# A change to a kernel

A Trainium2 kernel in Tile for eight cores. Each change is traced through the code before it is run; then its result is given, and at the end why.

## The inputs

From the reference program:

~~~python
kernel_name = 'mk_rec_standalone_d1_rec_r8_39ea29'
_drawn_inputs = setup_float32
def setup_float32(seed: int=0):
    np.random.seed(seed)
    _w = jnp.asarray
    def _rec_inputs():
        import jax
        import jax.numpy as jnp
        _rk = jax.random.key(0)
        r_features = jax.random.uniform(jax.random.fold_in(_rk, 1), (512, 2, 5128), jnp.float32, 0.0, 1)
        r_stm = 0.00782532 + 1.00527 * jax.random.normal(jax.random.fold_in(_rk, 2), (512, 2, 1), jnp.float32)
        return (r_features, r_stm)
    r_features, r_stm = _rec_inputs()
    def _L0_rec_setup():
        import jax, jax.numpy as jnp
        import numpy as np
        B, P, NUM_FEATURES, M = (512, 2, 5128, 512)
        key = jax.random.key(0)
        ks = jax.random.split(key, 8)
        return {'features': jax.random.uniform(ks[0], (B, P, NUM_FEATURES), dtype=jnp.float32), 'stm': jax.random.normal(ks[1], (B, P, 1), dtype=jnp.float32), 'W_ft': jax.random.normal(ks[2], (M, NUM_FEATURES), dtype=jnp.float32) * 0.01, 'b_ft': jax.random.normal(ks[3], (M,), dtype=jnp.float32) * 0.01, 'W1': jax.random.normal(ks[4], (32, 2 * M), dtype=jnp.float32) * 0.05, 'b1': jax.random.normal(ks[5], (32,), dtype=jnp.float32) * 0.05, 'W2': jax.random.normal(ks[6], (1, 32), dtype=jnp.float32) * 0.1, 'b2': jax.random.normal(ks[7], (1,), dtype=jnp.float32) * 0.1}
    _L0_rec_all = _L0_rec_setup()
    _L0_rec_in = {k: v for k, v in _L0_rec_all.items() if k in ('W_ft', 'b_ft', 'W1', 'b1', 'W2', 'b2')}
    del _L0_rec_all
    return {'r_features': r_features, 'r_stm': r_stm, 'L0_rec_W_ft': _L0_rec_in['W_ft'], 'L0_rec_b_ft': _L0_rec_in['b_ft'], 'L0_rec_W1': _L0_rec_in['W1'], 'L0_rec_b1': _L0_rec_in['b1'], 'L0_rec_W2': _L0_rec_in['W2'], 'L0_rec_b2': _L0_rec_in['b2']}
def setup_float32(seed=0):
    import zlib
    import numpy as np
    out = dict(_drawn_inputs(seed))
    spreads = {}
    factors = {'L0_rec_b_ft': 2.8}
    for name, (base, spread) in spreads.items():
        noise = np.random.default_rng([zlib.crc32(name.encode()), seed]).standard_normal(out[name].shape)
        drawn = base * np.exp(spread * noise) if base else spread * noise
        out[name] = jnp.asarray(drawn.astype(out[name].dtype))
    for name, factor in factors.items():
        out[name] = (out[name] * factor).astype(out[name].dtype)
    return out
def setup_inputs():
    return {k: jnp.asarray(v).astype(jnp.bfloat16) for k, v in setup_float32(0).items()}
~~~

## The kernel

This version passes the check below.

~~~python
from concourse import bass, mybir
from concourse.libnrt import (
    PhysicalAddress,
    get_dma_mask_from_physical,
    logical_to_physical_core_id,
)
from concourse.masks import make_identity
CHIP = 8
NODE = 128
AX = ("core_a", "core_b", "hbm")
KT = 5
FS = 641
PAIRS = [("A", 4), ("B", 6), ("C", 2)]
STEP = {2 * _j + _s: (_n, _q, _s) for _j, (_n, _q) in enumerate(PAIRS) for _s in range(2)}
STEP[6] = ("s", 1, 0)
def input_shard_spec():
    return {
        "L0_rec_W_ft": (None, AX),
        "r_stm": (AX, None, None),
    }
def _mask(src, dst, n):
    free = get_dma_mask_from_physical(src, dst)
    eng = [e for e in range(16) if free >> e & 1][:n]
    return sum(1 << e for e in eng), len(eng)
def kernel(tc, ins, outs):
    nc = tc.nc
    bf = mybir.dt.bfloat16
    f32 = mybir.dt.float32
    A = mybir.AluOpType
    ET = mybir.EngineType
    RELU = mybir.ActivationFunctionType.Relu
    COPY = mybir.ActivationFunctionType.Copy
    X, W = ins["r_features"], ins["L0_rec_W_ft"]
    Xr = X[:, :, :].rearrange("b p f -> (b p) f")
    out = outs[0]
    with (
        tc.sbuf_pool(name="s", bufs=1) as pool,
        tc.psum_pool(name="ring", bufs=4) as ring,
        tc.psum_pool(name="pone", bufs=1) as pone,
    ):
        wn = pool.tile([128, 4, FS], bf, name="wn")
        xn = [pool.tile([128, 640], bf, name=f"xn{s}") for s in range(2)]
        xp = {n: pool.tile([128, 8, 160], bf, name=f"xp{n}") for n in "BC"}
        xb = pool.tile([128, 4, 160], bf, name="xb")
        xo = pool.tile([128, 640], bf, name="xo")
        wt = pool.tile([128, KT, 512], bf, name="wt")
        xtc = pool.tile([128, KT, 256], bf, name="xtc")
        xt = {i: pool.tile([128, KT, 128], bf, name=f"xt{i}") for i in (0, 1, 2, 3, 6, 7)}
        xt |= {4 + s: xtc[:, :, 128 * s : 128 * s + 128] for s in range(2)}
        part = [pool.tile([128, 512], bf, name=f"part{s}") for s in range(6)]
        part += [pool.tile([128, 256], bf, name=f"part6{h}") for h in range(2)]
        recv = {f"{n}{j}": pool.tile([128, 512], bf, name=f"recv{n}{j}") for n, _ in PAIRS for j in range(2)}
        recv |= {f"s{h}": pool.tile([128, 256], bf, name=f"recvs{h}") for h in range(2)}
        slots = list(recv)
        sums = {n: pool.tile([128, 512], bf, name=f"sum{n}") for n in ("A", "B", "AB", "AC", "all")}
        ident = pool.tile([128, 128], bf, name="ident")
        diag = pool.tile([128, 128], bf, name="diag")
        junk = pool.tile([128, 512], bf, name="junk")
        xlt = pool.tile([9, 128], bf, name="xlt")
        stm_b = pool.tile([9, 128], bf, name="stm_b")
        xl9 = pool.tile([9, 128], bf, name="xl9")
        wl9 = pool.tile([9, 512], bf, name="wl9")
        wlr = pool.tile([1, 512], bf, name="wlr")
        stm_c = pool.tile([128, 1], bf, name="stm_c")
        stm_f = pool.tile([128, 1], f32, name="stm_f")
        w1n = pool.tile([128, 8, 32], bf, name="w1n")
        w1t = pool.tile([128, 8, 32], bf, name="w1t")
        b1r = pool.tile([1, 32], bf, name="b1r")
        b2r = pool.tile([1, 1], bf, name="b2r")
        w2c = pool.tile([32, 1], bf, name="w2c")
        ones = pool.tile([1, 64], bf, name="ones")
        warm = pool.tile([1, 64], bf, name="warm")
        l1 = [pool.tile([128, 128], bf, name=f"l1{h}") for h in range(4)]
        l2 = pool.tile([32, 64], bf, name="l2")
        res = pool.tile([1, 64], bf, name="res")
        clip = pool.tile([128, 128], f32, name="clip")
        one_c = pool.tile([128, 1], f32, name="one_c")
        gat = pool.tile([1, 8, 64], bf, name="gat")
        bank = [pone.tile([128, 512], f32, name=f"bank{h}") for h in range(4)]
        red = [t[:, 0:128] for t in bank]
        with (
            tc.manual_schedule(engines={ET.PE, ET.DVE, ET.Activation, ET.SP, ET.Pool}),
            tc.collective(
                replica_groups=[list(range(8))],
                shared_outs=[r[:] for r in recv.values()] + [gat[:], wl9[0:8, :]],
                sems=7,
            ) as cc,
        ):
            nc.vector.memset(xlt[:], 1.0)
            make_identity(nc, ident[:])
            def xor(p, s):
                return (p | s) - (p & s)
            def load_w(mb, eng):
                eng.dma_start(out=wn[:, mb, :], in_=W[128 * mb : 128 * mb + 128, :])
            load_w(0, nc.scalar)
            load_w(1, nc.scalar)
            pid = nc.sync.partition_id()
            f0 = pid * FS
            pair = ((pid + 4) & 6) * 128
            def load_a(s):
                nc.sync.dma_start(out=xn[s][:], in_=Xr[bass.ds(pair + 128 * s, 128), bass.ds(f0, 640)])
            load_a(0)
            load_w(2, nc.sync)
            load_w(3, nc.sync)
            load_a(1)
            def quarters(dst, row, n):
                for i in range(4):
                    nc.sync.dma_start(
                        out=dst[32 * i : 32 * i + 32],
                        in_=Xr[bass.ds(row, n), bass.ds(f0 + 160 * i, 160)].rearrange("(j b) c -> b j c", b=32),
                    )
            for n, q in PAIRS[1:]:
                quarters(xp[n], xor(pid & 6, q) * 128, 256)
            quarters(xb, xor(pid, 1) * 128, 128)
            nc.sync.dma_start(out=xo[:], in_=Xr[bass.ds(pid * 128, 128), bass.ds(f0, 640)])
            stm = ins["r_stm"][:, :, :].rearrange("b p o -> (b p o)")
            nc.gpsimd.dma_start(out=wlr[:], in_=W[:, 640:641].rearrange("m o -> o m"))
            nc.gpsimd.dma_start(out=stm_c[:], in_=stm.unsqueeze(1))
            nc.gpsimd.dma_start(out=stm_b[:], in_=stm.unsqueeze(0).to_broadcast([9, 128]))
            w1v = ins["L0_rec_W1"][:, :].rearrange("n (c i a) -> i n c a", i=4, a=32)
            for i in range(4):
                nc.sync.dma_start(out=w1n[32 * i : 32 * i + 32], in_=w1v[i])
            nc.sync.dma_start(
                out=xlt[0:8, :], in_=Xr[bass.ds(pid * 128, 128), 640 : 8 * FS : FS].rearrange("n r -> r n")
            )
            nc.sync.dma_start(out=wl9[8:9, :], in_=ins["L0_rec_b_ft"][:].unsqueeze(0))
            nc.sync.dma_start(out=b1r[:], in_=ins["L0_rec_b1"][:].unsqueeze(0))
            nc.sync.dma_start(out=b2r[:], in_=ins["L0_rec_b2"][:].unsqueeze(0))
            nc.sync.dma_start(out=w2c[:], in_=ins["L0_rec_W2"][:, :].rearrange("o k -> k o"))
            nc.vector.memset(junk[:], 0.0)
            nc.vector.memset(ones[:], 1.0)
            nc.vector.memset(one_c[:], 1.0)
            nc.vector.memset(gat[:], 0.0)
            nc.scalar.copy(warm[:], ones[:])
            idle = ring.tile([128, 512], f32, name="acc")
            for w in (512, 512, 512, 512, 256):
                nc.tensor.matmul(idle[:, 0:w], lhsT=junk[:, 0:128], rhs=junk[:, 0:w], start=True, stop=True)
            def transposes(src, dst, spec):
                v = src[:, 0:640].rearrange("p (c k) -> p k c", k=KT)
                for t, ks, copy in spec:
                    t = t[:].bitcast(bf)[:, 0 : 128 * len(ks)].rearrange("p (k c) -> p k c", c=128)
                    for k in ks:
                        nc.tensor.transpose(t[:, k - ks[0], :], v[:, k], ident[:])
                    copy(dst[:, ks[0] : ks[-1] + 1, :], t)
            def wcols(mb):
                return wt[:, :, 128 * mb : 128 * mb + 128]
            def dve_xpose(dst, src):
                v = src.rearrange("p j (a k) -> p k j a", k=KT)
                for k in range(KT):
                    nc.vector.transpose(dst[:, k, :], v[:, k])
            def acc():
                return ring.tile([128, 512], f32, name="acc")
            def mm(a, i, lo=0, hi=512):
                for k in range(KT):
                    nc.tensor.matmul(a, lhsT=xt[i][:, k, :], rhs=wt[:, k, lo:hi], start=k == 0, stop=k == KT - 1)
            def into_red(src, lo, dg, mb, last=False):
                nc.tensor.matmul(
                    red[mb], lhsT=src[:, lo : lo + 128], rhs=dg, start=False, stop=last, skip_group_check=True
                )
            sem = {n: cc.sems[{"A": 0, "B": 6, "C": 1 + (n == "C1")}.get(n[0], 3 + (n == "s1"))] for n in slots}
            cnt = {}
            def send(steps):
                for arm in tc.SwitchCoreId([ET.Pool], n=2 * NODE):
                    par = arm.node_id_4 & 1
                    rank = arm.logical % CHIP
                    base = arm.logical % NODE - rank
                    src = arm.pa.phys % NODE
                    for i in steps:
                        n, q, s = STEP[min(i, 6)]
                        if n == "s":
                            to, slot = rank ^ 1, f"s{i - 6}"
                        else:
                            to, slot = ((rank & 6) ^ q) + s, f"{n}{rank & 1}"
                        dst = logical_to_physical_core_id(base + to, par, trn_type="TRN2")
                        pa = PhysicalAddress.from_phys(dst)
                        mask, cnt[slot] = _mask(src, dst, 8 if q & 4 else 16)
                        cc.remote_dma(
                            recv[slot][:], part[i][:], remote_sem=sem[slot],
                            pid=pa.pnc, routing_id=pa.rid, dma_engine_mask=mask,
                        )
            def arrived(*names):
                cc.wait_inc(sem[names[0]], sum(cnt[n] for n in names), acquire=[recv[n][:] for n in names])
            def add(dst, x, y):
                nc.vector.tensor_tensor(dst[:], x[:], y[:], op=A.add)
            vcopy, scopy = nc.vector.tensor_copy, nc.scalar.copy
            lo, hi, full = range(0, 2), range(2, 5), range(0, 5)
            transposes(wn[:, 0, :], wcols(0), [(bank[0], full, vcopy)])
            transposes(wn[:, 1, :], wcols(1), [(bank[1], full, scopy)])
            transposes(xn[0], xt[0], [(bank[3], lo, scopy), (bank[2], hi, vcopy)])
            transposes(wn[:, 2, :], wcols(2), [(bank[0], full, vcopy)])
            transposes(wn[:, 3, :], wcols(3), [(bank[1], lo, scopy), (bank[3], hi, vcopy)])
            a = acc()
            mm(a[:, 0:256], 0, 0, 256)
            transposes(xn[1], xt[1], [(bank[2], lo, scopy), (bank[0], hi, vcopy)])
            mm(a[:, 256:512], 0, 256, 512)
            nc.scalar.copy(part[0][:], a[:])
            cc.remote_dma_broadcast_einops(
                wl9[0:8, :], wlr[:], remote_sem=cc.sems[0], repeat="R p f -> S (R p) f"
            )
            nc.scalar.copy(stm_f[:], stm_c[:])
            nc.scalar.activation(diag[:], ident[:], COPY, scale=stm_f[:, 0:1])
            for i in (2, 3):
                dve_xpose(xt[i], xp["B"][:, 4 * i - 8 : 4 * i - 4, :])
            dve_xpose(xtc, xp["C"][:])
            for i in range(1, 4):
                a = acc()
                mm(a[:], i)
                nc.scalar.copy(part[i][:], a[:])
            dve_xpose(xt[6], xb[:])
            for i in range(4, 6):
                a = acc()
                mm(a[:], i)
                nc.scalar.copy(part[i][:], a[:])
            v = xo[:].rearrange("p (c k) -> p k c", k=KT)
            for k in range(KT):
                t = bank[k // 4][:, 128 * (k % 4) : 128 * (k % 4) + 128]
                nc.tensor.matmul(t, lhsT=v[:, k], rhs=diag[:], start=True, stop=True)
            scopy(xt[7][:, 0:4, :], bank[0][:].rearrange("p (k c) -> p k c", c=128))
            scopy(xt[7][:, 4, :], bank[1][:, 0:128])
            for h in range(2):
                a = acc()
                mm(a[:, 0:256], 6, 256 * h, 256 * h + 256)
                nc.scalar.copy(part[6 + h][:], a[:, 0:256])
            send(range(8))
            first = ("A0", "A1")
            cc.wait_inc(
                sem["A0"], 16 + sum(cnt[n] for n in first), acquire=[recv[n][:] for n in first] + [wl9[0:8, :]]
            )
            arrived("B0", "B1")
            for n in ("C0", "C1", "s0", "s1"):
                arrived(n)
            add(sums["A"], recv["A0"], recv["A1"])
            add(sums["B"], recv["B0"], recv["B1"])
            add(sums["AB"], sums["A"], sums["B"])
            nc.vector.tensor_tensor(xl9[:], xlt[:], stm_b[:], op=A.mult)
            nc.vector.transpose(w1t[:].rearrange("p c n -> p (c n)"), w1n[:].rearrange("p c n -> p (c n)"))
            for mb in range(4):
                for k in range(KT):
                    nc.tensor.matmul(
                        red[mb], lhsT=wt[:, k, 128 * mb : 128 * mb + 128],
                        rhs=xt[7][:, k, :],
                        start=k == 0, stop=False, skip_group_check=True,
                    )
            add(sums["AC"], sums["AB"], recv["C0"])
            add(sums["all"], sums["AC"], recv["C1"])
            for mb in range(4):
                into_red(wl9, 128 * mb, xl9[:], mb)
            ps2 = acc()[0:32, 0:64]
            ps3 = acc()[0:1, 0:64]
            for mb in range(4):
                into_red(recv[f"s{mb // 2}"], 128 * (mb % 2), diag[:], mb)
            for mb in range(4):
                into_red(sums["all"], 128 * mb, diag[:], mb, True)
                if mb == 1:
                    nc.scalar.activation(clip[:], red[mb], RELU, bias=one_c[:], scale=-1.0)
                    nc.scalar.activation(l1[mb][:], clip[:], RELU, bias=one_c[:], scale=-1.0)
                else:
                    nc.vector.tensor_scalar(l1[mb][:], red[mb], 0.0, 1.0, op0=A.max, op1=A.min)
            nc.tensor.matmul(ps2, lhsT=b1r[:], rhs=ones[:], start=True, stop=False)
            nc.tensor.matmul(ps3, lhsT=b2r[:], rhs=ones[:], start=True, stop=False)
            for mb in range(4):
                for p in range(2):
                    nc.tensor.matmul(
                        ps2, lhsT=w1t[:, 4 * p + mb, :], rhs=l1[mb][:, p::2],
                        start=False, stop=(mb == 3 and p == 1),
                    )
            nc.vector.tensor_scalar(l2[:], ps2, 0.0, 1.0, op0=A.max, op1=A.min)
            nc.tensor.matmul(ps3, lhsT=w2c[:], rhs=l2[:], start=False, stop=True)
            nc.vector.tensor_copy(res[:], ps3)
            for arm in tc.SwitchCoreId([ET.Pool], n=2 * NODE):
                par = arm.node_id_4 & 1
                rank = arm.logical % CHIP
                base = arm.logical % NODE - rank
                dst = logical_to_physical_core_id(base, par, trn_type="TRN2")
                pa = PhysicalAddress.from_phys(dst)
                mask, n = _mask(arm.pa.phys % NODE, dst, 16)
                mask &= -mask
                cc.remote_dma(
                    gat[:, rank, :], res[:], remote_sem=cc.sems[5],
                    pid=pa.pnc, routing_id=pa.rid, dma_engine_mask=mask,
                )
            for arm in tc.SwitchCoreId([ET.Pool], n=2 * NODE):
                if arm.logical % CHIP == 0:
                    cc.wait_inc(cc.sems[5], 8, acquire=[gat[:]])
        nc.sync.dma_start(out=out[:, :].rearrange("(x n) o -> x (n o)", x=1), in_=gat[:].rearrange("p r n -> p (r n)"))
~~~

## The check

Each version is built for the chip and then run in the instruction-level simulator with its race detector on. The run must end, and the outputs must be finite and agree with the reference within bounds. A version can fail by a data race, a semaphore race, a deadlock, NaN or inf, wrong values, a read of memory that it has not written, or a refusal by the build. The simulator fills memory that was never written with NaN and refuses most reads of bytes that still belong to an earlier tile. Tile gives a tile its slot at its first write; tiles of one tag take their slots in the order in which the code first writes them, while other ready work may be reordered; a deadlock over slots is found when the kernel is built.

## Change 1, to the kernel above

~~~diff
--- before.py
+++ after.py
@@ -58,8 +58,8 @@
         junk = pool.tile([128, 512], bf, name="junk")
         xlt = pool.tile([9, 128], bf, name="xlt")
         stm_b = pool.tile([9, 128], bf, name="stm_b")
-        xl9 = pool.tile([9, 128], bf, name="xl9")
-        wl9 = pool.tile([9, 512], bf, name="wl9")
+        xl9 = pool.tile([128, 128], bf, name="xl9")
+        wl9 = pool.tile([128, 512], bf, name="wl9")
         wlr = pool.tile([1, 512], bf, name="wlr")
         stm_c = pool.tile([128, 1], bf, name="stm_c")
         stm_f = pool.tile([128, 1], f32, name="stm_f")
@@ -87,21 +87,28 @@
             ) as cc,
         ):
             nc.vector.memset(xlt[:], 1.0)
+            nc.vector.memset(wl9[32:64, :], 0.0)
+            nc.vector.memset(wl9[64:128, :], 0.0)
+            nc.vector.memset(junk[:], 0.0)
+            nc.vector.memset(xl9[:], 0.0)
             make_identity(nc, ident[:])
             def xor(p, s):
                 return (p | s) - (p & s)
             def load_w(mb, eng):
                 eng.dma_start(out=wn[:, mb, :], in_=W[128 * mb : 128 * mb + 128, :])
-            load_w(0, nc.scalar)
-            load_w(1, nc.scalar)
+            load_w(0, nc.sync)
+            load_w(1, nc.sync)
             pid = nc.sync.partition_id()
             f0 = pid * FS
-            pair = ((pid + 4) & 6) * 128
+            pid2 = nc.scalar.partition_id()
+            pair = ((pid2 + 4) & 6) * 128
             def load_a(s):
-                nc.sync.dma_start(out=xn[s][:], in_=Xr[bass.ds(pair + 128 * s, 128), bass.ds(f0, 640)])
+                nc.scalar.dma_start(
+                    out=xn[s][:], in_=Xr[bass.ds(pair + 128 * s, 128), bass.ds(pid2 * FS, 640)]
+                )
             load_a(0)
-            load_w(2, nc.sync)
-            load_w(3, nc.sync)
+            load_w(2, nc.scalar)
+            load_w(3, nc.scalar)
             load_a(1)
             def quarters(dst, row, n):
                 for i in range(4):
@@ -115,19 +122,19 @@
             nc.sync.dma_start(out=xo[:], in_=Xr[bass.ds(pid * 128, 128), bass.ds(f0, 640)])
             stm = ins["r_stm"][:, :, :].rearrange("b p o -> (b p o)")
             nc.gpsimd.dma_start(out=wlr[:], in_=W[:, 640:641].rearrange("m o -> o m"))
+            nc.gpsimd.dma_start(out=wl9[9:32, :], in_=junk[9:32, :])
             nc.gpsimd.dma_start(out=stm_c[:], in_=stm.unsqueeze(1))
             nc.gpsimd.dma_start(out=stm_b[:], in_=stm.unsqueeze(0).to_broadcast([9, 128]))
+            nc.sync.dma_start(
+                out=xlt[0:8, :], in_=Xr[bass.ds(pid * 128, 128), 640 : 8 * FS : FS].rearrange("n r -> r n")
+            )
             w1v = ins["L0_rec_W1"][:, :].rearrange("n (c i a) -> i n c a", i=4, a=32)
             for i in range(4):
                 nc.sync.dma_start(out=w1n[32 * i : 32 * i + 32], in_=w1v[i])
-            nc.sync.dma_start(
-                out=xlt[0:8, :], in_=Xr[bass.ds(pid * 128, 128), 640 : 8 * FS : FS].rearrange("n r -> r n")
-            )
             nc.sync.dma_start(out=wl9[8:9, :], in_=ins["L0_rec_b_ft"][:].unsqueeze(0))
             nc.sync.dma_start(out=b1r[:], in_=ins["L0_rec_b1"][:].unsqueeze(0))
             nc.sync.dma_start(out=b2r[:], in_=ins["L0_rec_b2"][:].unsqueeze(0))
             nc.sync.dma_start(out=w2c[:], in_=ins["L0_rec_W2"][:, :].rearrange("o k -> k o"))
-            nc.vector.memset(junk[:], 0.0)
             nc.vector.memset(ones[:], 1.0)
             nc.vector.memset(one_c[:], 1.0)
             nc.vector.memset(gat[:], 0.0)
@@ -232,7 +239,7 @@
             add(sums["A"], recv["A0"], recv["A1"])
             add(sums["B"], recv["B0"], recv["B1"])
             add(sums["AB"], sums["A"], sums["B"])
-            nc.vector.tensor_tensor(xl9[:], xlt[:], stm_b[:], op=A.mult)
+            nc.vector.tensor_tensor(xl9[0:9, :], xlt[:], stm_b[:], op=A.mult)
             nc.vector.transpose(w1t[:].rearrange("p c n -> p (c n)"), w1n[:].rearrange("p c n -> p (c n)"))
             for mb in range(4):
                 for k in range(KT):
@@ -242,27 +249,29 @@
                         start=k == 0, stop=False, skip_group_check=True,
                     )
             add(sums["AC"], sums["AB"], recv["C0"])
-            add(sums["all"], sums["AC"], recv["C1"])
+            for h in range(2):
+                c = slice(256 * h, 256 * h + 256)
+                nc.vector.tensor_tensor(sums["all"][:, c], sums["AC"][:, c], recv[f"s{h}"][:], op=A.add)
             for mb in range(4):
                 into_red(wl9, 128 * mb, xl9[:], mb)
             ps2 = acc()[0:32, 0:64]
             ps3 = acc()[0:1, 0:64]
             for mb in range(4):
-                into_red(recv[f"s{mb // 2}"], 128 * (mb % 2), diag[:], mb)
+                into_red(recv["C1"], 128 * mb, diag[:], mb)
             for mb in range(4):
                 into_red(sums["all"], 128 * mb, diag[:], mb, True)
-                if mb == 1:
+                if mb == 0:
                     nc.scalar.activation(clip[:], red[mb], RELU, bias=one_c[:], scale=-1.0)
                     nc.scalar.activation(l1[mb][:], clip[:], RELU, bias=one_c[:], scale=-1.0)
                 else:
                     nc.vector.tensor_scalar(l1[mb][:], red[mb], 0.0, 1.0, op0=A.max, op1=A.min)
             nc.tensor.matmul(ps2, lhsT=b1r[:], rhs=ones[:], start=True, stop=False)
             nc.tensor.matmul(ps3, lhsT=b2r[:], rhs=ones[:], start=True, stop=False)
-            for mb in range(4):
+            for mb in (1, 2, 3, 0):
                 for p in range(2):
                     nc.tensor.matmul(
                         ps2, lhsT=w1t[:, 4 * p + mb, :], rhs=l1[mb][:, p::2],
-                        start=False, stop=(mb == 3 and p == 1),
+                        start=False, stop=(mb == 0 and p == 1),
                     )
             nc.vector.tensor_scalar(l2[:], ps2, 0.0, 1.0, op0=A.max, op1=A.min)
             nc.tensor.matmul(ps3, lhsT=w2c[:], rhs=l2[:], start=False, stop=True)
~~~

### Trace

1. Hunks in the diff's order.
- `xl9` and `wl9` grow from 9 to 128 partitions; free sizes 128 and 512 bf16 stay.
- DVE gains memsets of `wl9[32:64]`, `wl9[64:128]` and `xl9`; the `junk` memset moves up to join them.
- `load_w(0)` and `load_w(1)` move to the SP queue; `load_a(0)`, `load_a(1)`, `load_w(2)` and `load_w(3)` move to the ACT queue, with `pid2` read on ACT.
- A Pool DMA copies `junk[9:32]` to `wl9[9:32]`; the `xlt` load is issued before the `w1n` loads.
- The `xl9` product writes only `xl9[0:9]`.
- `sums["all"]` now adds `s0`/`s1` by halves; `recv["C1"]` goes through PE with `diag`.
- ACT clips bank 0 instead of bank 1; the `ps2` order becomes 1, 2, 3, 0 and the stop moves. No semaphore index, count or pool tag changes.

2. Are all bytes of the enlarged stationary operand written? `into_red(wl9, 128 * mb, xl9[:], mb)` reads `wl9[:, 128*mb : +128]`, 128 partitions. Rows 0-7 come from `remote_dma_broadcast_einops(wl9[0:8, :], ...)`, row 8 from the `L0_rec_b_ft` DMA, rows 9-31 from `in_=junk[9:32, :]`, rows 32-63 and 64-127 from the memsets. The five ranges are disjoint, add to 128 and each covers all 512 columns. Nothing stays NaN.

3. The moving operand: `memset(xl9[:], 0.0)` covers 128 x 128, then `xl9[0:9, :]` receives `xlt * stm_b`. The shapes [9,128] match on all three operands and all start at partition 0. Rows 9-127 contribute 0 x 0, so each `red[mb]` gets the same nine-row sum. K is 128 for both operands and the output is [128,128], a legal matmul.

4. Could the DMA from `junk` read it before it is zeroed? `nc.vector.memset(junk[:], 0.0)` now precedes `nc.gpsimd.dma_start(out=wl9[9:32, :], ...)` in code, so a read-after-write edge from DVE to the Pool queue is recorded and a semaphore is generated. Later accesses to `junk` are only PE reads. Starting at partition 9 would be questionable for a compute engine, but this is a DMA; source and destination take 23 partitions from dim 0 with 1024-byte rows. The two memsets start at 32 and 64, on quadrant boundaries.

5. Could a peer's early broadcast collide with these local writes? The remote write lands on rows 0-7 only, the shared range is still `wl9[0:8, :]`, and no added write touches it. The wait value `16 + sum(cnt...)` on `sem["A0"]` acquires the same slice, and the other rows reach PE through ordinary tracked dependencies. No race found here.

6. SBUF space: the Bass allocator reserves a small tile's bytes on all 128 partitions, so `xl9` (256 bytes) and `wl9` (1024 bytes) per partition are unchanged.

7. Registers and addresses: `pair` and `pid2 * FS` are both built from `nc.scalar.partition_id()` and used only in a `nc.scalar.dma_start`; `f0` stays with SP uses (`quarters`, `xo`). For rank 0, `pair` = 4*128 = 512; rank 3: (7&6)*128 = 768; rank 7: (11&6)*128 = 256. The largest row end is 768+128+128 = 1024 and the largest column end is 7*641+640 = 5127, under 5128. In bounds, and the values equal the old ones.

8. The two queues: the Trainium skill's page on DMA says DMAs through one engine are not ordered and that only the completion semaphore gives order. The moved loads write different tiles or disjoint `wn[:, mb, :]` slices, and each transpose reading them has its own tracked edge. ACT issues four DMAs with no input dependency before `nc.scalar.copy(warm...)`. The early `xlt` DMA still follows `memset(xlt[:], 1.0)` in code, a tracked write-after-write edge over rows 0-7.

9. Is the sum still complete? Before: A0+A1+B0+B1+C0+C1 in `sums["all"]`, with s0/s1 through PE. After: `sums["AC"]` = A+B+C0; h=0 adds `s0` to columns 0-255, h=1 adds `s1` to columns 256-511; the four `into_red(recv["C1"], 128*mb, ...)` cover columns 0-511 of C1. Part 6+h was computed from `256*h`, so the columns agree. Each term occurs once, and one bf16 rounding is merely moved to another term.

10. Are the moved reads acquired? `for n in ("C0", "C1", "s0", "s1"): arrived(n)` acquires all four before any consumer in code, so DVE reading `s0` and PE reading `C1` are ordered behind them. `send(range(8))` comes earlier and fills `cnt`. DVE operands [128,256] match and start at partition 0.

11. PSUM: `red[0]` lies in `bank[0]`, whose last PE write is `into_red(sums["all"], 0, ..., True)`. ACT reads bank 0; DVE reads banks 1, 2, 3 for mb = 1, 2, 3. PE is still writing banks 1-3 while ACT reads bank 0, which is a different bank. Bank 0's earlier contents were copied to `xt[7]` before `start=k == 0` rewrites it, and that edge is unchanged. The first-matmul flag of each group clears only its own bank.

12. The ACT clip: `clip` = relu(1-x), then relu(1-clip) gives min(max(x,0),1): x=-1 gives 2 then 0; x=0.5 gives 0.5; x=3 gives 0 then 1. The value is right for mb=0.

13. The `ps2` loop: `b1r` starts it; the trips are mb=1 (p=0,1), 2, 3, then 0; stop falls at mb=0, p=1, the eighth and last. `w1t[:, 4*p+mb]` still pairs with `l1[mb][:, p::2]`. Every `l1[mb]` is produced from banks finished earlier on PE, so no cycle forms. `acc()` calls keep their number and order.

14. Weighing: the riskiest new access is PE reading all 128 partitions of `wl9`, with five writers; it is closed by `wl9[9:32, :]` from the zeroed `junk` plus the two memsets. The remaining doubt is the builder's handling of the ACT-side core id, whose body is not printed. The forecast is a pass.

Verdict before the run: it passes the check (chance of passing: 88 in 100).

### Result

The version passed the check.

## Why change 1 passed

A near version failed with a data race:

~~~text
concourse.bass_interp.WorkerRaceCondition: Worker process crashed during simulation: 1 (exit code 1), 2 (exit code 1), 3 (exit code 1), 5 (exit code 1), 6 (exit code 1), 7 (exit code 1), 8 (exit code 1)
Worker 1 raised bass_rust.RaceCondition: Multi-core race on wl9_145: prior op issued by core 0, current op issued by core 3 (detected on core 0)
WRITE(wl9_145) without proper synchronization with prior op WRITE(wl9_145) which is core 0 DVE instruction #2, but this WRITE is only synchronized with core 0 DVE instructions through #0.
[cut]
~~~

From that version to this one:

~~~diff
--- before.py
+++ after.py
@@ -88,5 +88,7 @@
         ):
             nc.vector.memset(xlt[:], 1.0)
-            nc.vector.memset(wl9[:], 0.0)
+            nc.vector.memset(wl9[32:64, :], 0.0)
+            nc.vector.memset(wl9[64:128, :], 0.0)
+            nc.vector.memset(junk[:], 0.0)
             nc.vector.memset(xl9[:], 0.0)
             make_identity(nc, ident[:])
@@ -121,4 +123,5 @@
             stm = ins["r_stm"][:, :, :].rearrange("b p o -> (b p o)")
             nc.gpsimd.dma_start(out=wlr[:], in_=W[:, 640:641].rearrange("m o -> o m"))
+            nc.gpsimd.dma_start(out=wl9[9:32, :], in_=junk[9:32, :])
             nc.gpsimd.dma_start(out=stm_c[:], in_=stm.unsqueeze(1))
             nc.gpsimd.dma_start(out=stm_b[:], in_=stm.unsqueeze(0).to_broadcast([9, 128]))
@@ -133,5 +136,4 @@
             nc.sync.dma_start(out=b2r[:], in_=ins["L0_rec_b2"][:].unsqueeze(0))
             nc.sync.dma_start(out=w2c[:], in_=ins["L0_rec_W2"][:, :].rearrange("o k -> k o"))
-            nc.vector.memset(junk[:], 0.0)
             nc.vector.memset(ones[:], 1.0)
             nc.vector.memset(one_c[:], 1.0)
~~~

The place where this could most easily have broken is rows 0-7 of the enlarged `wl9`. Every core's `remote_dma_broadcast_einops(wl9[0:8, :], wlr[:], ...)` pushes into those rows on its peers, and nothing printed makes a peer's push wait for this core's DVE.

The near version cleared the whole tile with `nc.vector.memset(wl9[:], 0.0)`. Its message names that kind of pair: a WRITE of `wl9_145` issued by core 3 against core 0 DVE instruction #2, synchronized with core 0 DVE only through #0. That memset is the near version's only DVE write of `wl9`, so #2 is that memset.

The passing version keeps every local write out of rows 0-7: `memset(wl9[32:64, :], 0.0)`, `memset(wl9[64:128, :], 0.0)`, the Pool DMA `out=wl9[9:32, :], in_=junk[9:32, :]`, and the `L0_rec_b_ft` load into `wl9[8:9, :]`. In the kernel before the change, row 8 was the only local write.

The rule, from the message: a peer's remote write and a local write to the same bytes need an order between them, and program order on one core gives none to another core. On the reading side, the `cc.wait_inc` on `sem["A0"]` acquires `wl9[0:8, :]`, so the later `into_red(wl9, ...)` waits for the pushes. The `junk` memset stands before the DMA that copies it.

The trace in hindsight. Steps 2 and 5 decided it: five disjoint ranges totalling 8+1+23+32+64 = 128 rows, with "no added write touches" rows 0-7. Recounted, both hold, as do the bounds in step 7 (768+128+128 = 1024; 7*641+640 = 5127) and the sum in step 9. Step 5 named the hazard that the near version hit, though without asking what a full-tile memset would do. Step 14 left the ACT-side `partition_id()` open because its body is not printed; the pass settles that for the build and simulator. Step 4 relies on Tile's dependency tracking from DVE to the Pool queue, which the pass supports in the simulator; a chip was not run.

To carry over. When a tile that peers write remotely is enlarged and its padding must be zeroed, list each local writer's rows against the remotely written slice; a whole-tile clear races with a peer's push unless something orders that push after it.
